# A change to a kernel

A Trainium2 kernel in raw Bass. Each change is traced through the code before it is run; then its result is given, and at the end why.

## The inputs

From the reference program:

~~~python
kernel_name = 'mk_xattn_ffn_d2_seqx_r4_0efcf5'
~~~

The reference program's inputs, by name, type and shape:

~~~text
x: float32 [4, 1024, 256]
ctx_512: float32 [4, 77, 128]
L0_xattn_Wq: float32 [256, 256]
L0_xattn_bq: float32 [256]
L0_xattn_Wk: float32 [128, 256]
L0_xattn_bk: float32 [256]
L0_xattn_Wv: float32 [128, 256]
L0_xattn_bv: float32 [256]
L0_xattn_Wo: float32 [256, 256]
L0_xattn_bo: float32 [256]
L0_ffn_wg: float32 [256, 8]
L0_ffn_w1: float32 [8, 256, 512]
L0_ffn_w3: float32 [8, 256, 512]
L0_ffn_w2: float32 [8, 512, 256]
L1_xattn_Wq: float32 [256, 256]
L1_xattn_Wkv: float32 [512, 128]
L1_xattn_Wo: float32 [256, 256]
L1_ffn_router_W: float32 [256, 15]
L1_ffn_router_b: float32 [15]
L1_ffn_sW1: float32 [256, 256]
L1_ffn_sb1: float32 [256]
L1_ffn_sW2: float32 [256, 256]
L1_ffn_sb2: float32 [256]
L1_ffn_eW1: float32 [15, 256, 256]
L1_ffn_eb1: float32 [15, 256]
L1_ffn_eW2: float32 [15, 256, 256]
L1_ffn_eb2: float32 [15, 256]
~~~

## The kernel

This version passes the check below. Parts that the changes do not touch are left out, as marked.

~~~python
from contextlib import ExitStack
import concourse.bass as bass
from concourse import mybir
ALU = mybir.AluOpType
ACT = mybir.ActivationFunctionType
F32 = mybir.dt.float32
F32R = mybir.dt.float32r
I32 = mybir.dt.int32
BF16 = mybir.dt.bfloat16
AX_X = mybir.AxisListType.X
P = 128
BATCH, SEQ, D = 4, 1024, 256
TOK = BATCH * SEQ
NT = TOK // P
GT = 4
GN = GT * P
NG = TOK // GN
DC = D // P
KV, CTX = 77, 128
H, DH = 16, 16
HC = H // DC
EPS = 1e-5
E0, CAP, HID0 = 8, 1024, 512
E1, TOP, HID1 = 15, 3, 256
BANK = 512
class Sem:
    def __init__(self, handle):
        self.handle, self.value = handle, 0
    def mark(self, by):
        self.value += by
        return (self, self.value)
class Lane:
    def __init__(self):
        self.steps, self.seen = [], {}
    def wait(self, *marks):
        for m in marks:
            if m is not None and self.seen.get(m[0], 0) < m[1]:
                self.seen[m[0]] = m[1]
                self.steps.append(lambda eng, m=m: eng.wait_ge(m[0].handle, m[1]))
    def do(self, call, sem=None, by=1):
        if sem is None:
            self.steps.append(call)
            return None
        self.steps.append(lambda eng: call(eng).then_inc(sem.handle, by))
        return sem.mark(by)
    def play(self, eng):
        for s in self.steps:
            s(eng)
class Banks:
    def __init__(self, tensors):
        self.tensors, self.free, self.n = tensors, [None] * len(tensors), 0
    def take(self):
        i = self.n % len(self.tensors)
        self.n += 1
        return i, self.tensors[i], self.free[i]
    def release(self, i, mark):
        self.free[i] = mark
def interleave(*streams):
    live = [[g, n] for g, n in streams]
    while live:
        for item in list(live):
            for _ in range(item[1]):
                try:
                    next(item[0])
                except StopIteration:
                    live.remove(item)
                    break
def f(ap):
    return ap.bitcast(F32)
def build(nc, A, out):
    pe, act, dve, pool, sp = (Lane() for _ in range(5))
    ctx = ExitStack()
    names = {}
    def sem(name):
        if name not in names:
            names[name] = Sem(ctx.enter_context(nc.semaphore("s_" + name)))
        return names[name]
    def sb(stack, name, shape, dt=F32):
        return stack.enter_context(nc.sbuf_tensor(name, shape, dt))
    with ctx:
        bank = [ctx.enter_context(nc.psum_tensor(f"bank{i}", [P, BANK], F32)) for i in range(8)]
        x_sb = sb(ctx, "x_sb", [P, NT, D])
        ident = sb(ctx, "ident", [P, P])
        neg_half = sb(ctx, "neg_half", [P, GT])
        phase_end = sem("phase_end")
        s_const = sem("const")
        zero = pool.do(lambda e: e.memset(ident[:, :], 0.0), s_const)
        pool.wait(zero)
        pool.do(lambda e: e.affine_select(out=ident[:, :], in_=ident[:, :], compare_op=ALU.not_equal, fill=1.0,
                                          base=0, pattern=[[-1, P]], channel_multiplier=1), s_const)
        const_done = pool.do(lambda e: e.memset(neg_half[:, :], -0.5), s_const)
        x_in = A["x"].rearrange("b (t p) d -> p (b t) d", p=P)
        x_ready = []
        for g in range(NG):
            x_ready.append([sp.do(lambda e, g=g: e.dma_start(x_sb[:, g * GT:(g + 1) * GT, :],
                                                             x_in[:, g * GT:(g + 1) * GT, :]), sem(f"x_io{g}"), 16)])
        def end_phase():
            for lane in (pe, act, dve, pool, sp):
                lane.do(lambda e: e.drain(), phase_end)
            for lane in (pe, act, dve, pool, sp):
                lane.wait((phase_end, phase_end.value))
        def split_weights(stack, name, source, shape, stage, arrived):
            hi, lo = sb(stack, name + "_hi", shape, F32R), sb(stack, name + "_lo", shape, F32R)
            pool.wait(arrived)
            m = pool.do(lambda e: e.tensor_copy(hi[:], stage), sem("weights"))
            pool.wait(m)
            m = pool.do(lambda e: e.tensor_tensor(lo[:], stage, f(hi[:]), ALU.subtract), sem("weights"))
            return hi, lo, m
        def matmul3(o, w_hi, w_lo, x_hi, x_lo, first, last, done=None):
            pe.do(lambda e: e.matmul(o, w_hi, x_hi, start=first, stop=False))
            pe.do(lambda e: e.matmul(o, w_lo, x_hi, start=False, stop=False))
            return pe.do(lambda e: e.matmul(o, w_hi, x_lo, start=False, stop=last), done)
        def layernorm(g, tmp, xn, ready, free):
            b = g % 2
            stats, mv, rstd = tmp
            dve.wait(*ready)
            for j in range(GT):
                m = dve.do(lambda e, j=j: e.bn_stats(stats[:, b, j, :], x_sb[:, g * GT + j, :]), sem("ln_stats"))
            dve.wait(m)
            for j in range(GT):
                m = dve.do(lambda e, j=j: e.bn_aggr(mv[:, b, j, :], stats[:, b, j, :]), sem("ln_stats"))
            dve.wait(m)
            m = dve.do(lambda e: e.tensor_scalar(rstd[:, b, 0, :], mv[:, b, :, 1], EPS, None, ALU.add), sem("ln_var"))
            pool.wait(m, const_done)
            m = pool.do(lambda e: e.tensor_tensor(rstd[:, b, 1, :], rstd[:, b, 0, :], neg_half[:, :], ALU.pow),
                        sem("ln_rstd"))
            dve.wait(m, *free)
            for j in range(GT):
                m = dve.do(lambda e, j=j: e.tensor_scalar(xn[:, j, :], x_sb[:, g * GT + j, :], mv[:, b, j, 0:1],
                                                          rstd[:, b, 1, j:j + 1], ALU.subtract, ALU.mult),
                           sem("ln_out"))
            return m
        def transpose_split(banks, src, src_ready, hi, lo, free, what):
            marks = []
            for c in range(DC):
                i, w, bank_free = banks.take()
                pe.wait(bank_free, src_ready, const_done)
                for j in range(GT):
                    m = pe.do(lambda e, w=w, c=c, j=j: e.transpose(w[:, j * P:(j + 1) * P],
                                                                   src[:, j, c * P:(c + 1) * P], ident[:, :]),
                              sem(what + "_T") if j == GT - 1 else None)
                act.wait(m, *free)
                m = act.do(lambda e, w=w, c=c: e.activation(hi[:, c, :], w[:, :], ACT.Copy), sem(what + "_hi"))
                dve.wait(m, *free)
                m = dve.do(lambda e, w=w, c=c: e.tensor_tensor(lo[:, c, :], w[:, :], f(hi[:, c, :]), ALU.subtract),
                           sem(what + "_lo"))
                banks.release(i, m)
                marks.append(m)
                yield
            return marks[-1]
        def attention(L, wq_d, wk_d, wv_d, wo_d, bq_d, bk_d, bv_d, bo_d, xr):
            st = ExitStack()
            with st:
# ... lines 154 to 165 left out
                with ExitStack() as s2:
# ... lines 167 to 175 left out
                    bvb = sb(s2, n + "bvb", [KV, D])
                    def load(dst, src, name):
                        return sp.do(lambda e: e.dma_start(dst, src), sem("attn_in_" + name), 16)
                    ctx_in = load(ctx_sb[:], A["ctx_512"].rearrange("b s c -> s b c"), "ctx")
# ... lines 180 to 204 left out
                    for part, (hi, lo), arrived in ((0, (wq_hi, wq_lo), wq_in), (1, (wo_hi, wo_lo), wo_in)):
                        src = stage[:, part * DC:(part + 1) * DC, :]
                        pool.wait(arrived)
                        m = pool.do(lambda e, hi=hi, src=src: e.tensor_copy(hi[:], src), sem("attn_w"))
                        pool.wait(m)
# ... lines 210 to 271 left out
                xn = sb(st, n + "xn", [P, GT, D])
# ... lines 273 to 286 left out
                M = {}
                def mark(what, g):
                    return M.get((what, g))
                def front(g):
# ... lines 291 to 295 left out
                    for m_ in range(DC):
                        i, w, bf = work.take()
                        pe.wait(bf, M["xT", g], w_done)
                        for c in range(DC):
                            ws = slice(m_ * P, (m_ + 1) * P)
# ... lines 301 to 313 left out
                    dst = qaug[g % 2]
                    sp.wait(M["q", g], mark("s_p", g - 2))
                    s_q = sem(f"attn_qaug{g % 2}")
                    for r in range(4):
# ... lines 318 to 347 left out
                    work.release(i, m)
                    sp.wait(m)
                    M["qaug", g] = sp.do(lambda e, dst=dst: e.dma_start(
                        f(dst[96:96 + H, :, :, :]).rearrange("p m r t -> p (m r) t"),
# ... lines 352 to 411 left out
                for g in range(NG + 1):
# ... lines 413 to 419 left out
                    if g > 0 and g < NG:
                        bk = back(g - 1)
                        for _ in range(GT):
                            next(bk)
                        streams[0] = (bk, 1)
                    interleave(*streams)
                end_phase()
            return [[M["x", g]] for g in range(NG)]
        def experts_swiglu(xr):
            st = ExitStack()
            with st:
                n = "e0_"
                xn = sb(st, n + "xn", [P, NT, D])
                gate = sb(st, n + "gate", [P, NT, E0])
                s_gate = sem(n + "gate")
                with ExitStack() as s2:
                    work = Banks([bank[i] for i in range(3)])
                    ln_tmp = (sb(s2, n + "stats", [P, 2, GT, 6]), sb(s2, n + "mv", [P, 2, GT, 2]),
                              sb(s2, n + "rstd", [P, 2, 2, GT]))
                    xT = [sb(s2, n + f"xT{i}", [P, DC, GN]) for i in range(2)]
                    wg = sb(s2, n + "wg", [P, DC, E0])
                    lg = sb(s2, n + "lg", [P, NT, E0])
                    pr = sb(s2, n + "pr", [P, NT, E0])
                    red = sb(s2, n + "red", [P, 3, NT])
                    wg_in = sp.do(lambda e: e.dma_start(wg[:], A["L0_ffn_wg"].rearrange("(c p) n -> p c n", p=P)),
                                  sem(n + "wg"), 16)
                    logits = bank[7]
                    xT_used = [None, None]
                    for g in range(NG):
                        ln = layernorm(g, ln_tmp, xn[:, g * GT:(g + 1) * GT, :], xr[g], [])
                        for c in range(DC):
                            i, w, bf = work.take()
                            pe.wait(bf, ln)
                            for j in range(GT):
                                m = pe.do(lambda e, w=w, g=g, c=c, j=j: e.transpose(
                                    w[:, j * P:(j + 1) * P], xn[:, g * GT + j, c * P:(c + 1) * P], ident[:, :]),
                                    sem(n + "xT_p") if j == GT - 1 else None)
                            act.wait(m, xT_used[g % 2])
                            m = act.do(lambda e, w=w, g=g, c=c: e.activation(xT[g % 2][:, c, :], w[:, :], ACT.Copy),
                                       sem(n + "xT"))
                            work.release(i, m)
# ... lines 461 to 467 left out
                        xT_used[g % 2] = m
                    def bc(k):
                        return red[:, k, :].rearrange("p (t o) -> p t o", o=1).broadcast_to([P, NT, E0])
                    lgv = logits[:, 0:NT * E0].rearrange("p (t e) -> p t e", e=E0)
                    dve.wait(m)
                    m = dve.do(lambda e: e.tensor_reduce(red[:, 0, :], lgv, AX_X, ALU.max), s_gate)
                    dve.wait(m)
                    m = dve.do(lambda e: e.tensor_tensor(lg[:], lgv, bc(0), ALU.subtract), s_gate)
                    act.wait(m)
                    m = act.do(lambda e: e.activation(lg[:], lg[:], ACT.Exp), sem(n + "exp"))
                    dve.wait(m)
                    m = dve.do(lambda e: e.tensor_reduce(red[:, 1, :], lg[:], AX_X, ALU.add), s_gate)
                    dve.wait(m)
                    m = dve.do(lambda e: e.reciprocal(red[:, 2, :], red[:, 1, :]), s_gate)
                    dve.wait(m)
                    m = dve.do(lambda e: e.tensor_tensor(
                        pr[:].rearrange("p t e -> p e t"), lg[:].rearrange("p t e -> p e t"),
                        red[:, 2, :].rearrange("p (o t) -> p o t", o=1).broadcast_to([P, E0, NT]), ALU.mult), s_gate)
                    select_tokens(s2, n, pr, gate, m)
                    end_phase()
                ffn_blocks(st, n, xn, gate)
                end_phase()
        NCH = P // E0
        CHT = NT // NCH
        CHN = CHT * P
        def select_tokens(s2, n, pr, gate, ready):
            s = sem(n + "sel")
            cb = Banks([bank[3], bank[4]])
            prc = sb(s2, n + "prc", [P, CHT, E0, NCH])
            prT = sb(s2, n + "prT", [P, CHN])
            junk = sb(s2, n + "junk", [P, CHN])
            cnt = sb(s2, n + "cnt", [P, 2])
            cand = sb(s2, n + "cand", [P, 2], I32)
            flip = sb(s2, n + "flip", [P, 1], I32)
            bits = sb(s2, n + "bits", [P, 31], I32)
            same = sb(s2, n + "same", [P, E0, NCH])
            before = sb(s2, n + "before", [P, E0, NCH])
            eq = sb(s2, n + "eq", [P, CHN])
            gt = sb(s2, n + "gt", [P, CHN])
            rank = sb(s2, n + "rank", [P, CHN])
            zeros = sb(s2, n + "zeros", [P, CHN])
            tot = sb(s2, n + "tot", [P, 4])
# ... lines 510 to 523 left out
            same2, before2 = same[:].rearrange("p e c -> p (e c)"), before[:].rearrange("p e c -> p (e c)")
            dve.wait(ready)
            m = dve.do(lambda e: e.tensor_copy(prc[:].rearrange("p j e c -> p e c j"),
                                               pr[:].rearrange("p (c j) e -> p e c j", j=CHT)), s)
# ... lines 528 to 532 left out
                          sem(n + "selp"))
# ... lines 534 to 545 left out
                          sem(n + "selp"))
# ... lines 547 to 566 left out
                       sem(n + "selp"))
            dve.wait(m)
            m = dve.do(lambda e: e.tensor_tensor_scan(rank[:], eq[:], zeros[:], 0.0, ALU.add, ALU.add), s)
            dve.wait(m1)
            m2 = dve.do(lambda e, w=w: e.tensor_copy(tot[:, 2:4], w[:, 0:2]), s)
            cb.release(i, m2)
            dve.wait(m2)
            m = dve.do(lambda e: e.tensor_tensor(tot[:, 0:1], tot[:, 2:3], tot[:, 3:4], ALU.add), s)
            dve.wait(m)
            m = dve.do(lambda e: e.tensor_scalar(rank[:], rank[:], tot[:, 0:1], float(CAP), ALU.add, ALU.is_le), s)
            dve.wait(m)
            m = dve.do(lambda e: e.tensor_tensor(eq[:], eq[:], rank[:], ALU.mult), s)
            dve.wait(m)
            m = dve.do(lambda e: e.tensor_tensor(gt[:], gt[:], eq[:], ALU.add), s)
            dve.wait(m)
            m = dve.do(lambda e: e.tensor_tensor(prT[:], prT[:], gt[:], ALU.mult), s)
            pe.wait(m)
            i, w, bf = cb.take()
            pe.wait(bf)
            for j in range(CHT):
                m = pe.do(lambda e, w=w, j=j: e.transpose(w[:, j * P:(j + 1) * P], prT[:, j * P:(j + 1) * P],
                                                          ident[:, :]), sem(n + "selp"))
            dve.wait(m)
            m = dve.do(lambda e, w=w: e.tensor_copy(gate[:].rearrange("p (c j) e -> p j e c", j=CHT),
                                                    w[:, 0:CHN].rearrange("p (j e c) -> p j e c", j=CHT, e=E0)), s)
            cb.release(i, m)
        def ffn_blocks(st, n, xn, gate):
            tb, ab, yb = Banks(bank[0:2]), Banks(bank[2:6]), Banks(bank[6:8])
            HCH = HID0 // P
            xs = sb(st, n + "xs", [P, GT, D])
            xT = [(sb(st, n + f"xs_hi{i}", [P, DC, GN], F32R), sb(st, n + f"xs_lo{i}", [P, DC, GN], F32R))
                  for i in range(2)]
            hT = (sb(st, n + "h_hi", [P, HCH, GN], F32R), sb(st, n + "h_lo", [P, HCH, GN], F32R))
            silu = [sb(st, n + f"silu{i}", [P, GN]) for i in range(2)]
            h32 = [sb(st, n + f"h32_{i}", [P, GN]) for i in range(2)]
            cols = (DC * HID0, DC * HID0, HCH * D)
            stage = sb(st, n + "stage", [P, sum(cols)])
            wts = [(sb(st, n + f"w_hi{i}", [P, sum(cols)], F32R), sb(st, n + f"w_lo{i}", [P, sum(cols)], F32R))
                   for i in range(2)]
            M = {}
            def mark(*k):
                return M.get(k)
            def weights(e):
                at = 0
                for k, name in enumerate(("w1", "w3", "w2")):
                    src = A["L0_ffn_" + name][e].rearrange("(c p) n -> p c n", p=P)
                    dst = stage[:, at:at + cols[k]].rearrange("p (c n) -> p c n", c=src.shape[1])
                    sp.wait(mark("w", e - 1, k))
                    arrived = sp.do(lambda q, dst=dst, src=src: q.dma_start(dst, src), sem(n + "stage" + name), 16)
                    hi, lo = (t[:, at:at + cols[k]] for t in wts[e % 2])
                    raw = stage[:, at:at + cols[k]]
                    pool.wait(arrived, mark("y_p", (e - 1) * NG - 1))
                    m = pool.do(lambda q, hi=hi, raw=raw: q.tensor_copy(hi, raw), sem(n + "w"))
                    pool.wait(m)
                    M["w", e, k] = pool.do(lambda q, hi=hi, lo=lo, raw=raw: q.tensor_tensor(lo, raw, f(hi),
                                                                                           ALU.subtract), sem(n + "w"))
                    at += cols[k]
            def wview(e, k, part):
                at = sum(cols[:k])
                return wts[e % 2][part][:, at:at + cols[k]].rearrange("p (c n) -> p c n", n=HID0 if k < 2 else D)
            def load(i):
                e, g = divmod(i, NG)
                for j in range(GT):
                    t = g * GT + j
                    dve.wait(mark("xT", i - 1))
                    m = dve.do(lambda q, t=t, j=j: q.tensor_scalar(xs[:, j, :], xn[:, t, :], gate[:, t, e:e + 1], None,
                                                                   ALU.mult), sem(n + "xs"))
                m = yield from transpose_split(tb, xs, m, xT[i % 2][0], xT[i % 2][1], [mark("h_p", i - 2)], n + "x")
                M["xT", i] = m
            def hidden(i):
                e = i // NG
                x_hi, x_lo = xT[i % 2]
                for m_ in range(HCH):
                    ia, wa, fa = ab.take()
                    ib, wb, fb = ab.take()
                    ws = slice(m_ * P, (m_ + 1) * P)
                    pe.wait(M["xT", i], M["w", e, 1])
                    for k, w, bf in ((0, wa, fa), (1, wb, fb)):
                        pe.wait(bf)
                        for c in range(DC):
                            m = matmul3(w[:, :], wview(e, k, 0)[:, c, ws], wview(e, k, 1)[:, c, ws], x_hi[:, c, :],
                                        x_lo[:, c, :], c == 0, c == DC - 1, sem(n + "h_p"))
                        if k == 0:
                            act.wait(m, mark("h32", i, m_ - 2) if m_ > 1 else mark("h32", i - 1, m_ + HCH - 2))
                            ms = act.do(lambda q, w=w, m_=m_: q.activation(silu[m_ % 2][:], w[:, :], ACT.Silu),
                                        sem(n + "silu"))
                            ab.release(ia, ms)
                    M["h_p", i] = m
                    dve.wait(m, ms, mark("h_hi", i, m_ - 2) if m_ > 1 else mark("h_hi", i - 1, m_ + HCH - 2))
                    m = dve.do(lambda q, w=wb, m_=m_: q.tensor_tensor(h32[m_ % 2][:], silu[m_ % 2][:], w[:, :],
                                                                     ALU.mult), sem(n + "h32"))
                    ab.release(ib, m)
                    M["h32", i, m_] = m
                    act.wait(m, mark("y_p", i - 1))
                    m = act.do(lambda q, m_=m_: q.activation(hT[0][:, m_, :], h32[m_ % 2][:], ACT.Copy),
                               sem(n + "h_hi"))
                    M["h_hi", i, m_] = m
                    dve.wait(m, mark("y_p", i - 1))
                    m = dve.do(lambda q, m_=m_: q.tensor_tensor(hT[1][:, m_, :], h32[m_ % 2][:],
                                                               f(hT[0][:, m_, :]), ALU.subtract), sem(n + "h_lo"))
                    M["h", i] = m
                    yield
            def output(i):
                e, g = divmod(i, NG)
                for j in range(GT):
                    iy, w, bf = yb.take()
                    ts = slice(j * P, (j + 1) * P)
                    pe.wait(bf, M["h", i], M["w", e, 2])
                    for c in range(HCH):
                        m = matmul3(w[:, 0:D], hT[0][:, c, ts], hT[1][:, c, ts], wview(e, 2, 0)[:, c, :],
                                    wview(e, 2, 1)[:, c, :], c == 0, c == HCH - 1, sem(n + "y_p"))
                    M["y_p", i] = m
                    xt = x_sb[:, g * GT + j, :]
                    dve.wait(m, mark("x", i - 1))
                    m = dve.do(lambda q, w=w, xt=xt: q.tensor_tensor(xt, w[:, 0:D], xt, ALU.add), sem(n + "x"))
                    yb.release(iy, m)
                    M["x", i] = m
                    yield
            NB = E0 * NG
            weights(0)
            interleave((load(0), 1))
            for i in range(NB):
                if i % NG == 1 and i // NG + 1 < E0:
                    weights(i // NG + 1)
                interleave((hidden(i), 1), *([(load(i + 1), 1)] if i + 1 < NB else []))
                interleave((output(i), 1))
        def experts_relu(xr):
            st = ExitStack()
            with st:
                n = "e1_"
                NE = E1 + 1
                cw = sb(st, n + "cw", [P, NT, NE])
                cwT = sb(st, n + "cwT", [NE, NT, P])
                b2 = sb(st, n + "b2", [NE, D])
                b1 = sb(st, n + "b1", [P, NE, HID1 // P])
# ... lines 702 to 710 left out
                with ExitStack() as s2:
# ... lines 712 to 714 left out
                    xn = sb(s2, n + "xn", [P, GT, D])
# ... lines 716 to 718 left out
                    lg = sb(s2, n + "lg", [P, NT, E1])
                    pr = sb(s2, n + "pr", [P, NT, E1])
                    red = sb(s2, n + "red", [P, 3, NT])
                    top8 = sb(s2, n + "top8", [P, NT, 8])
                    eq = sb(s2, n + "eq", [P, NT, E1])
                    gt = sb(s2, n + "gt", [P, NT, E1])
                    rank = sb(s2, n + "rank", [P, NT * E1])
# ... lines 726 to 734 left out
                    for g in range(NG):
                        ln = layernorm(g, ln_tmp, xn, xr[g], [xT_p])
                        for c in range(DC):
                            i, w, bf = work.take()
                            pe.wait(bf, ln)
                            for j in range(GT):
                                m = pe.do(lambda e, w=w, c=c, j=j: e.transpose(
# ... lines 742 to 765 left out
                    s = sem(n + "route")
                    def bc(a, e=E1):
                        return a.rearrange("p (t o) -> p t o", o=1).broadcast_to([P, NT, e])
                    def step(fn, *marks):
                        dve.wait(*(marks or (last[0],)))
                        last[0] = dve.do(fn, s)
# ... lines 772 to 824 left out
                HCH = HID1 // P
# ... lines 826 to 832 left out
                M = {}
                def mark(*k):
                    return M.get(k)
                def weights(e):
                    at = 0
                    for k, (name, sname) in enumerate((("eW1", "sW1"), ("eW2", "sW2"))):
                        src = (A["L1_ffn_" + name][e] if e < E1 else A["L1_ffn_" + sname]).rearrange(
                            "(c p) n -> p c n", p=P)
                        raw = stage[:, at:at + cols[k]]
                        sp.wait(mark("w", e - 1, k))
                        arrived = sp.do(lambda q, raw=raw, src=src: q.dma_start(
                            raw.rearrange("p (c n) -> p c n", c=src.shape[1]), src), sem(n + "stage" + name), 16)
                        hi, lo = (t[:, at:at + cols[k]] for t in wts[e % 2])
                        pool.wait(arrived, mark("y_p", (e - 1) * NG - 1))
                        m = pool.do(lambda q, hi=hi, raw=raw: q.tensor_copy(hi, raw), sem(n + "w"))
                        pool.wait(m)
                        M["w", e, k] = pool.do(lambda q, hi=hi, lo=lo, raw=raw: q.tensor_tensor(
                            lo, raw, f(hi), ALU.subtract), sem(n + "w"))
                        at += cols[k]
                def wview(e, k, part):
                    at = sum(cols[:k])
                    return wts[e % 2][part][:, at:at + cols[k]].rearrange("p (c n) -> p c n", c=2)
                def hidden(i):
                    e, g = divmod(i, NG)
                    x_hi, x_lo = xT[g]
                    for m_ in range(HCH):
                        ia, w, bf = ab.take()
                        ws = slice(m_ * P, (m_ + 1) * P)
                        pe.wait(bf, xT_done[g], M["w", e, 0])
                        for c in range(DC):
                            m = matmul3(w[:, :], wview(e, 0, 0)[:, c, ws], wview(e, 0, 1)[:, c, ws], x_hi[:, c, :],
                                        x_lo[:, c, :], c == 0, c == DC - 1, sem(n + "h_p"))
                        act.wait(m, mark("h_lo", i - 1, m_), *b1_in)
                        m = act.do(lambda q, w=w, m_=m_, e=e: q.activation(h32[m_][:], w[:, :], ACT.Relu,
                                                                         bias=b1[:, e, m_:m_ + 1]), sem(n + "h32"))
                        ab.release(ia, m)
                        act.wait(m, mark("y_p", i - 2))
                        m = act.do(lambda q, m_=m_: q.activation(hT[i % 2][0][:, m_, :], h32[m_][:], ACT.Copy),
                                   sem(n + "h_hi"))
                        dve.wait(m)
                        m = dve.do(lambda q, m_=m_: q.tensor_tensor(hT[i % 2][1][:, m_, :], h32[m_][:],
                                                                   f(hT[i % 2][0][:, m_, :]), ALU.subtract),
                                   sem(n + "h_lo"))
                        M["h_lo", i, m_] = m
                        M["h", i] = m
                        yield
                def output(i):
                    e, g = divmod(i, NG)
                    h_hi, h_lo = hT[i % 2]
                    for j in range(GT):
                        iy, w, bf = yb.take()
                        ts = slice(j * P, (j + 1) * P)
                        pe.wait(bf, M["h", i], M["w", e, 1])
                        for c in range(HCH):
                            m = matmul3(w[:, 0:D], h_hi[:, c, ts], h_lo[:, c, ts], wview(e, 1, 0)[:, c, :],
                                        wview(e, 1, 1)[:, c, :], c == 0, c == HCH - 1, sem(n + "y_p"))
                        M["y_p", i] = m
                        t = g * GT + j
                        dve.wait(m, mark("x", i - 1))
                        m = dve.do(lambda q, w=w, t=t: q.scalar_tensor_tensor(
                            out=x_sb[:, t, :], in0=w[:, 0:D], scalar=cw[:, t, e:e + 1], in1=x_sb[:, t, :],
                            op0=ALU.mult, op1=ALU.add), sem(n + "x"))
                        yb.release(iy, m)
                        M["x", i] = m
                        if j % 2:
                            yield
                    if e == NE - 1:
                        store_group(g, m)
                NB = NE * NG
# ... lines 902 to 907 left out
        out_v = out.rearrange("b (t p) d -> p (b t) d", p=P)
        def store_group(g, ready):
            sp.wait(ready)
            stored.append(sp.do(lambda e: e.dma_start(out_v[:, g * GT:(g + 1) * GT, :],
                                                      x_sb[:, g * GT:(g + 1) * GT, :]), sem(f"x_io{g}"), 16))
        xr = attention(0, A["L0_xattn_Wq"], A["L0_xattn_Wk"], A["L0_xattn_Wv"], A["L0_xattn_Wo"], A["L0_xattn_bq"],
                       A["L0_xattn_bk"], A["L0_xattn_bv"], A["L0_xattn_bo"], x_ready)
        experts_swiglu(xr)
        xr = attention(1, A["L1_WqT"], A["L1_WkT"], A["L1_WvT"], A["L1_WoT"], None, None, None, None,
                       [[] for _ in range(NG)])
        experts_relu(xr)
        sp.wait(*stored)
        block = ctx.enter_context(nc.Block())
        @block.sync
        def _(eng):
            sp.play(eng)
        @block.gpsimd
        def _(eng):
            pool.play(eng)
        @block.scalar
        def _(eng):
            act.play(eng)
        @block.vector
        def _(eng):
            dve.play(eng)
        @block.tensor
        def _(eng):
            pe.play(eng)
_DIRECT = ["x", "ctx_512", "L0_xattn_Wq", "L0_xattn_bq", "L0_xattn_Wk", "L0_xattn_bk", "L0_xattn_Wv", "L0_xattn_bv",
# ... lines 937 to 939 left out
def kernel(**inputs):
# ... lines 941 to 953 left out
    for name, a in laid.items():
        arrays[f"in_{name}"] = np.ascontiguousarray(a)
        aps[name] = nc.dram_tensor(f"in_{name}", a.shape, mybir.dt.from_np(a.dtype), kind="ExternalInput").ap()
    out = nc.dram_tensor("out_x", (BATCH, SEQ, D), F32, kind="ExternalOutput").ap()
# ... lines 958 to 961 left out
~~~

## The check

Each version is built for the chip and then run in the instruction-level simulator with its race detector on. The run must end, and the outputs must be finite and agree with the reference within bounds. A version can fail by a data race, a semaphore race, a deadlock, NaN or inf, wrong values, a read of memory that it has not written, or a refusal by the build. The simulator fills memory that was never written with NaN and refuses most reads of bytes that still belong to an earlier tile.

## Change 1, to the kernel above

~~~diff
--- before.py
+++ after.py
@@ -83,6 +83,8 @@
         ident = sb(ctx, "ident", [P, P])
         neg_half = sb(ctx, "neg_half", [P, GT])
         phase_end = sem("phase_end")
+        xn_d = nc.dram_tensor("xn_scratch", (TOK, D), F32, kind="Internal").ap()
+        acc_d = nc.dram_tensor("acc_scratch", (TOK, D), F32, kind="Internal").ap()
         s_const = sem("const")
         zero = pool.do(lambda e: e.memset(ident[:, :], 0.0), s_const)
         pool.wait(zero)
@@ -94,6 +96,8 @@
         for g in range(NG):
             x_ready.append([sp.do(lambda e, g=g: e.dma_start(x_sb[:, g * GT:(g + 1) * GT, :],
                                                              x_in[:, g * GT:(g + 1) * GT, :]), sem(f"x_io{g}"), 16)])
+        def rows(d):
+            return d.rearrange("(t p) d -> p t d", p=P)
         def end_phase():
             for lane in (pe, act, dve, pool, sp):
                 lane.do(lambda e: e.drain(), phase_end)
@@ -429,11 +433,12 @@
             st = ExitStack()
             with st:
                 n = "e0_"
-                xn = sb(st, n + "xn", [P, NT, D])
-                gate = sb(st, n + "gate", [P, NT, E0])
-                s_gate = sem(n + "gate")
+                score = sb(st, n + "score", [P, NT, E0])
+                slot = sb(st, n + "slot", [P, NT, E0])
+                acc_in = []
                 with ExitStack() as s2:
                     work = Banks([bank[i] for i in range(3)])
+                    xn = sb(s2, n + "xn", [P, NT, D])
                     ln_tmp = (sb(s2, n + "stats", [P, 2, GT, 6]), sb(s2, n + "mv", [P, 2, GT, 2]),
                               sb(s2, n + "rstd", [P, 2, 2, GT]))
                     xT = [sb(s2, n + f"xT{i}", [P, DC, GN]) for i in range(2)]
@@ -441,12 +446,20 @@
                     lg = sb(s2, n + "lg", [P, NT, E0])
                     pr = sb(s2, n + "pr", [P, NT, E0])
                     red = sb(s2, n + "red", [P, 3, NT])
+                    s_gate = sem(n + "gate")
                     wg_in = sp.do(lambda e: e.dma_start(wg[:], A["L0_ffn_wg"].rearrange("(c p) n -> p c n", p=P)),
                                   sem(n + "wg"), 16)
                     logits = bank[7]
                     xT_used = [None, None]
                     for g in range(NG):
-                        ln = layernorm(g, ln_tmp, xn[:, g * GT:(g + 1) * GT, :], xr[g], [])
+                        ts = slice(g * GT, (g + 1) * GT)
+                        sp.wait(*xr[g])
+                        acc_in.append(sp.do(lambda e, ts=ts: e.dma_start(rows(acc_d)[:, ts, :], x_sb[:, ts, :]),
+                                            sem(f"x_io{g}"), 16))
+                        ln = layernorm(g, ln_tmp, xn[:, ts, :], xr[g], [])
+                        sp.wait(ln)
+                        xn_out = sp.do(lambda e, ts=ts: e.dma_start(rows(xn_d)[:, ts, :], xn[:, ts, :]),
+                                       sem("xn_out"), 16)
                         for c in range(DC):
                             i, w, bf = work.take()
                             pe.wait(bf, ln)
@@ -480,17 +493,15 @@
                     dve.wait(m)
                     m = dve.do(lambda e: e.reciprocal(red[:, 2, :], red[:, 1, :]), s_gate)
                     dve.wait(m)
-                    m = dve.do(lambda e: e.tensor_tensor(
-                        pr[:].rearrange("p t e -> p e t"), lg[:].rearrange("p t e -> p e t"),
-                        red[:, 2, :].rearrange("p (o t) -> p o t", o=1).broadcast_to([P, E0, NT]), ALU.mult), s_gate)
-                    select_tokens(s2, n, pr, gate, m)
+                    m = dve.do(lambda e: e.tensor_tensor(pr[:], lg[:], bc(2), ALU.mult), s_gate)
+                    select_tokens(s2, n, pr, score, slot, m)
                     end_phase()
-                ffn_blocks(st, n, xn, gate)
+                ffn_blocks(st, n, score, slot, xn_out, acc_in)
                 end_phase()
         NCH = P // E0
         CHT = NT // NCH
         CHN = CHT * P
-        def select_tokens(s2, n, pr, gate, ready):
+        def select_tokens(s2, n, pr, score, slot, ready):
             s = sem(n + "sel")
             cb = Banks([bank[3], bank[4]])
             prc = sb(s2, n + "prc", [P, CHT, E0, NCH])
@@ -579,33 +590,130 @@
             dve.wait(m)
             m = dve.do(lambda e: e.tensor_tensor(gt[:], gt[:], eq[:], ALU.add), s)
             dve.wait(m)
-            m = dve.do(lambda e: e.tensor_tensor(prT[:], prT[:], gt[:], ALU.mult), s)
+            m = dve.do(lambda e: e.tensor_tensor_scan(rank[:], gt[:], zeros[:], 0.0, ALU.add, ALU.add), s)
             pe.wait(m)
             i, w, bf = cb.take()
             pe.wait(bf)
-            for j in range(CHT):
-                m = pe.do(lambda e, w=w, j=j: e.transpose(w[:, j * P:(j + 1) * P], prT[:, j * P:(j + 1) * P],
-                                                          ident[:, :]), sem(n + "selp"))
-            dve.wait(m)
-            m = dve.do(lambda e, w=w: e.tensor_copy(gate[:].rearrange("p (c j) e -> p j e c", j=CHT),
-                                                    w[:, 0:CHN].rearrange("p (j e c) -> p j e c", j=CHT, e=E0)), s)
-            cb.release(i, m)
-        def ffn_blocks(st, n, xn, gate):
-            tb, ab, yb = Banks(bank[0:2]), Banks(bank[2:6]), Banks(bank[6:8])
+            m1 = pe.do(lambda e, w=w: e.matmul(w[:, 0:1], before2, rank[:, CHN - 1:CHN], start=True, stop=True),
+                       sem(n + "selp"))
+            m = dve.do(lambda e: e.tensor_tensor(prT[:], prT[:], gt[:], ALU.mult), s)
+            dve.wait(m1)
+            m2 = dve.do(lambda e, w=w: e.tensor_copy(tot[:, 0:1], w[:, 0:1]), s)
+            cb.release(i, m2)
+            dve.wait(m2)
+            m2 = dve.do(lambda e: e.scalar_tensor_tensor(out=rank[:], in0=rank[:], scalar=tot[:, 0:1], in1=gt[:],
+                                                         op0=ALU.add, op1=ALU.mult), s)
+            for src, dst, off, done in ((prT, score, 0.0, m), (rank, slot, -1.0, m2)):
+                i, w, bf = cb.take()
+                pe.wait(bf, done)
+                for j in range(CHT):
+                    m = pe.do(lambda e, w=w, j=j, src=src: e.transpose(w[:, j * P:(j + 1) * P],
+                                                                       src[:, j * P:(j + 1) * P], ident[:, :]),
+                              sem(n + "selp"))
+                dve.wait(m)
+                m = dve.do(lambda e, w=w, dst=dst, off=off: e.tensor_scalar(
+                    dst[:].rearrange("p (c j) e -> p j e c", j=CHT),
+                    w[:, 0:CHN].rearrange("p (j e c) -> p j e c", j=CHT, e=E0), off, None, ALU.add), s)
+                cb.release(i, m)
+        def ffn_blocks(st, n, score, slot, xn_out, acc_in):
+            tb, ab, yb, lb = Banks(bank[0:2]), Banks(bank[2:5]), Banks(bank[5:7]), Banks(bank[7:8])
             HCH = HID0 // P
+            ST = CAP // P
+            NBE = ST // GT
+            NB = E0 * NBE
+            LT = 8
+            xg = [sb(st, n + f"xg{i}", [P, GT, D]) for i in range(2)]
             xs = sb(st, n + "xs", [P, GT, D])
             xT = [(sb(st, n + f"xs_hi{i}", [P, DC, GN], F32R), sb(st, n + f"xs_lo{i}", [P, DC, GN], F32R))
                   for i in range(2)]
-            hT = (sb(st, n + "h_hi", [P, HCH, GN], F32R), sb(st, n + "h_lo", [P, HCH, GN], F32R))
+            hT = [(sb(st, n + f"h_hi{i}", [P, HCH, GN], F32R), sb(st, n + f"h_lo{i}", [P, HCH, GN], F32R))
+                  for i in range(2)]
             silu = [sb(st, n + f"silu{i}", [P, GN]) for i in range(2)]
             h32 = [sb(st, n + f"h32_{i}", [P, GN]) for i in range(2)]
+            y_sb = [sb(st, n + f"y{i}", [P, GT, D]) for i in range(2)]
             cols = (DC * HID0, DC * HID0, HCH * D)
             stage = sb(st, n + "stage", [P, sum(cols)])
             wts = [(sb(st, n + f"w_hi{i}", [P, sum(cols)], F32R), sb(st, n + f"w_lo{i}", [P, sum(cols)], F32R))
                    for i in range(2)]
+            iota_row = sb(st, n + "iota_row", [P, P])
+            tok_id = sb(st, n + "tok_id", [P, NT])
+            slot_i = sb(st, n + "slot_i", [P, NT, E0], I32)
+            slot_col = sb(st, n + "slot_col", [P, NT, E0], I32)
+            slot_row = sb(st, n + "slot_row", [P, NT, E0], I32)
+            in_col = sb(st, n + "in_col", [P, NT, ST])
+            score_hi = sb(st, n + "score_hi", [P, NT], F32R)
+            score_lo = sb(st, n + "score_lo", [P, NT])
+            payload = sb(st, n + "payload", [P, NT, 3, ST], F32R)
+            in_row = [sb(st, n + f"in_row{i}", [P, LT, P], F32R) for i in range(2)]
+            ids = sb(st, n + "ids", [P, E0, ST], I32)
+            weight = sb(st, n + "weight", [P, E0, ST])
             M = {}
             def mark(*k):
                 return M.get(k)
+            s_iota = sem(n + "iota")
+            pool.do(lambda q: q.iota(iota_row[:], [[1, P]], base=0, channel_multiplier=0,
+                                     allow_small_or_imprecise_dtypes=True), s_iota)
+            iota_done = pool.do(lambda q: q.iota(tok_id[:], [[P, NT]], base=0, channel_multiplier=1,
+                                                 allow_small_or_imprecise_dtypes=True), s_iota)
+            s_list = sem(n + "list")
+            m = dve.do(lambda q: q.tensor_copy(slot_i[:], slot[:]), s_list)
+            dve.wait(m)
+            dve.do(lambda q: q.tensor_scalar(slot_row[:], slot_i[:], P - 1, None, ALU.bitwise_and), s_list)
+            slots_done = dve.do(lambda q: q.tensor_scalar(slot_col[:], slot_i[:], 7, None, ALU.arith_shift_right),
+                                s_list)
+            def over_cols(a):
+                return a.rearrange("p (t o) -> p t o", o=1).broadcast_to([P, NT, ST])
+            def lists(e):
+                dve.wait(slots_done, iota_done, mark("list_p", e - 1))
+                m = dve.do(lambda q: q.tensor_tensor(
+                    in_col[:], over_cols(slot_col[:, :, e]),
+                    iota_row[:, 0:ST].rearrange("p (o a) -> p o a", o=1).broadcast_to([P, NT, ST]), ALU.is_equal),
+                    s_list)
+                m = dve.do(lambda q: q.tensor_copy(score_hi[:], score[:, :, e]), s_list)
+                dve.wait(m)
+                m = dve.do(lambda q: q.tensor_tensor(score_lo[:], score[:, :, e], f(score_hi[:]), ALU.subtract),
+                           s_list)
+                dve.wait(m)
+                for k, v in enumerate((tok_id[:], f(score_hi[:]), score_lo[:])):
+                    m = dve.do(lambda q, k=k, v=v: q.tensor_tensor(payload[:, :, k, :], in_col[:], over_cols(v),
+                                                                   ALU.mult), s_list)
+                yield
+                il, w, bf = lb.take()
+                for s0 in range(0, NT, LT):
+                    b = s0 // LT % 2
+                    dve.wait(mark("in_row_p", b))
+                    m = dve.do(lambda q, s0=s0, b=b: q.tensor_tensor(
+                        in_row[b][:], slot_row[:, s0:s0 + LT, e].rearrange("p (t o) -> p t o", o=1)
+                        .broadcast_to([P, LT, P]),
+                        iota_row[:].rearrange("p (o r) -> p o r", o=1).broadcast_to([P, LT, P]), ALU.is_equal),
+                        s_list)
+                    pe.wait(bf, m)
+                    for t in range(s0, s0 + LT):
+                        m = pe.do(lambda q, w=w, t=t, s0=s0, b=b: q.matmul(
+                            w[:, 0:3 * ST], in_row[b][:, t - s0, :], payload[:, t, :, :].rearrange("p k a -> p (k a)"),
+                            start=(t == 0), stop=(t == NT - 1)), sem(n + "list_p"))
+                    M["in_row_p", b] = m
+                    yield
+                M["list_p", e] = m
+                dve.wait(m)
+                M["ids", e] = dve.do(lambda q, w=w: q.tensor_copy(ids[:, e, :], w[:, 0:ST]), s_list)
+                m = dve.do(lambda q, w=w: q.tensor_copy(weight[:, e, :], w[:, ST:2 * ST]), s_list)
+                dve.wait(m)
+                m = dve.do(lambda q, w=w: q.tensor_tensor(weight[:, e, :], w[:, 2 * ST:3 * ST], weight[:, e, :],
+                                                          ALU.add), s_list)
+                M["weight", e] = m
+                lb.release(il, m)
+                yield
+            def gather(i):
+                e, half = divmod(i, NBE)
+                pool.wait(xn_out, M["ids", e], mark("xs", i - 2))
+                for j in range(GT):
+                    a = half * GT + j
+                    m = pool.do(lambda q, j=j, a=a: q.indirect_dma_start(
+                        out=xg[i % 2][:, j, :], out_offset=None, in_=xn_d,
+                        in_offset=bass.IndirectOffsetOnAxis(ap=ids[:, e, a:a + 1], axis=0)),
+                        sem(n + f"gather{i % 2}"), 16)
+                M["xg", i] = m
             def weights(e):
                 at = 0
                 for k, name in enumerate(("w1", "w3", "w2")):
@@ -615,34 +723,36 @@
                     arrived = sp.do(lambda q, dst=dst, src=src: q.dma_start(dst, src), sem(n + "stage" + name), 16)
                     hi, lo = (t[:, at:at + cols[k]] for t in wts[e % 2])
                     raw = stage[:, at:at + cols[k]]
-                    pool.wait(arrived, mark("y_p", (e - 1) * NG - 1))
+                    pool.wait(arrived, mark("y_p", (e - 1) * NBE - 1))
                     m = pool.do(lambda q, hi=hi, raw=raw: q.tensor_copy(hi, raw), sem(n + "w"))
                     pool.wait(m)
                     M["w", e, k] = pool.do(lambda q, hi=hi, lo=lo, raw=raw: q.tensor_tensor(lo, raw, f(hi),
                                                                                            ALU.subtract), sem(n + "w"))
                     at += cols[k]
+                    yield
             def wview(e, k, part):
                 at = sum(cols[:k])
                 return wts[e % 2][part][:, at:at + cols[k]].rearrange("p (c n) -> p c n", n=HID0 if k < 2 else D)
             def load(i):
-                e, g = divmod(i, NG)
+                e, half = divmod(i, NBE)
+                dve.wait(M["xg", i], M["weight", e], mark("xT", i - 1))
                 for j in range(GT):
-                    t = g * GT + j
-                    dve.wait(mark("xT", i - 1))
-                    m = dve.do(lambda q, t=t, j=j: q.tensor_scalar(xs[:, j, :], xn[:, t, :], gate[:, t, e:e + 1], None,
-                                                                   ALU.mult), sem(n + "xs"))
+                    m = dve.do(lambda q, j=j: q.tensor_scalar(xs[:, j, :], xg[i % 2][:, j, :],
+                                                              weight[:, e, half * GT + j:half * GT + j + 1], None,
+                                                              ALU.mult), sem(n + "xs"))
+                M["xs", i] = m
                 m = yield from transpose_split(tb, xs, m, xT[i % 2][0], xT[i % 2][1], [mark("h_p", i - 2)], n + "x")
                 M["xT", i] = m
             def hidden(i):
-                e = i // NG
+                e = i // NBE
                 x_hi, x_lo = xT[i % 2]
+                h_hi, h_lo = hT[i % 2]
                 for m_ in range(HCH):
                     ia, wa, fa = ab.take()
                     ib, wb, fb = ab.take()
                     ws = slice(m_ * P, (m_ + 1) * P)
-                    pe.wait(M["xT", i], M["w", e, 1])
                     for k, w, bf in ((0, wa, fa), (1, wb, fb)):
-                        pe.wait(bf)
+                        pe.wait(bf, M["xT", i], M["w", e, k])
                         for c in range(DC):
                             m = matmul3(w[:, :], wview(e, k, 0)[:, c, ws], wview(e, k, 1)[:, c, ws], x_hi[:, c, :],
                                         x_lo[:, c, :], c == 0, c == DC - 1, sem(n + "h_p"))
@@ -657,39 +767,69 @@
                                                                      ALU.mult), sem(n + "h32"))
                     ab.release(ib, m)
                     M["h32", i, m_] = m
-                    act.wait(m, mark("y_p", i - 1))
-                    m = act.do(lambda q, m_=m_: q.activation(hT[0][:, m_, :], h32[m_ % 2][:], ACT.Copy),
+                    act.wait(m, mark("y_p", i - 2))
+                    m = act.do(lambda q, m_=m_: q.activation(h_hi[:, m_, :], h32[m_ % 2][:], ACT.Copy),
                                sem(n + "h_hi"))
                     M["h_hi", i, m_] = m
-                    dve.wait(m, mark("y_p", i - 1))
-                    m = dve.do(lambda q, m_=m_: q.tensor_tensor(hT[1][:, m_, :], h32[m_ % 2][:],
-                                                               f(hT[0][:, m_, :]), ALU.subtract), sem(n + "h_lo"))
+                    dve.wait(m)
+                    m = dve.do(lambda q, m_=m_: q.tensor_tensor(h_lo[:, m_, :], h32[m_ % 2][:],
+                                                               f(h_hi[:, m_, :]), ALU.subtract), sem(n + "h_lo"))
                     M["h", i] = m
                     yield
             def output(i):
-                e, g = divmod(i, NG)
+                e, half = divmod(i, NBE)
+                h_hi, h_lo = hT[i % 2]
                 for j in range(GT):
                     iy, w, bf = yb.take()
                     ts = slice(j * P, (j + 1) * P)
                     pe.wait(bf, M["h", i], M["w", e, 2])
                     for c in range(HCH):
-                        m = matmul3(w[:, 0:D], hT[0][:, c, ts], hT[1][:, c, ts], wview(e, 2, 0)[:, c, :],
+                        m = matmul3(w[:, 0:D], h_hi[:, c, ts], h_lo[:, c, ts], wview(e, 2, 0)[:, c, :],
                                     wview(e, 2, 1)[:, c, :], c == 0, c == HCH - 1, sem(n + "y_p"))
                     M["y_p", i] = m
-                    xt = x_sb[:, g * GT + j, :]
-                    dve.wait(m, mark("x", i - 1))
-                    m = dve.do(lambda q, w=w, xt=xt: q.tensor_tensor(xt, w[:, 0:D], xt, ALU.add), sem(n + "x"))
+                    act.wait(m, mark("scatter", i - 2))
+                    m = act.do(lambda q, w=w, j=j: q.activation(y_sb[i % 2][:, j, :], w[:, 0:D], ACT.Copy),
+                               sem(n + "y"))
                     yb.release(iy, m)
-                    M["x", i] = m
+                    M["y", i, j] = m
                     yield
-            NB = E0 * NG
-            weights(0)
+            def scatter(i):
+                e, half = divmod(i, NBE)
+                pool.wait(*acc_in, mark("scatter", e * NBE - 1), mark("scatter", e * NBE - 2))
+                for j in range(GT):
+                    a = half * GT + j
+                    pool.wait(M["y", i, j])
+                    m = pool.do(lambda q, j=j, a=a: q.indirect_dma_start(
+                        out=acc_d, out_offset=bass.IndirectOffsetOnAxis(ap=ids[:, e, a:a + 1], axis=0),
+                        in_=y_sb[i % 2][:, j, :], in_offset=None, compute_op=ALU.add), sem(n + f"scatter{i % 2}"), 16)
+                M["scatter", i] = m
+            interleave((lists(0), 1), (weights(0), 1))
+            gather(0)
             interleave((load(0), 1))
-            for i in range(NB):
-                if i % NG == 1 and i // NG + 1 < E0:
-                    weights(i // NG + 1)
-                interleave((hidden(i), 1), *([(load(i + 1), 1)] if i + 1 < NB else []))
-                interleave((output(i), 1))
+            gather(1)
+            for i in range(NB + 1):
+                if i > 1:
+                    scatter(i - 2)
+                if 0 < i < NB - 1:
+                    gather(i + 1)
+                streams = []
+                if i < NB:
+                    streams.append((hidden(i), 1))
+                if i > 0:
+                    streams.append((output(i - 1), 1))
+                if i + 1 < NB:
+                    streams.append((load(i + 1), 1))
+                if i < NB and i % NBE == 0 and i // NBE + 1 < E0:
+                    streams.append((lists(i // NBE + 1), 2))
+                interleave(*streams)
+                if i < NB and i % NBE == 0 and i // NBE + 1 < E0:
+                    interleave((weights(i // NBE + 1), 1))
+            scatter(NB - 1)
+            for g in range(NG):
+                ts = slice(g * GT, (g + 1) * GT)
+                sp.wait(M["scatter", NB - 1], M["scatter", NB - 2])
+                x_back.append([sp.do(lambda q, ts=ts: q.dma_start(x_sb[:, ts, :], rows(acc_d)[:, ts, :]),
+                                     sem(f"x_io{g}"), 16)])
         def experts_relu(xr):
             st = ExitStack()
             with st:
@@ -912,9 +1052,10 @@
                                                       x_sb[:, g * GT:(g + 1) * GT, :]), sem(f"x_io{g}"), 16))
         xr = attention(0, A["L0_xattn_Wq"], A["L0_xattn_Wk"], A["L0_xattn_Wv"], A["L0_xattn_Wo"], A["L0_xattn_bq"],
                        A["L0_xattn_bk"], A["L0_xattn_bv"], A["L0_xattn_bo"], x_ready)
+        x_back = []
         experts_swiglu(xr)
         xr = attention(1, A["L1_WqT"], A["L1_WkT"], A["L1_WvT"], A["L1_WoT"], None, None, None, None,
-                       [[] for _ in range(NG)])
+                       x_back)
         experts_relu(xr)
         sp.wait(*stored)
         block = ctx.enter_context(nc.Block())
~~~

### Trace

**1. Hunks.**
- `xn_scratch` and `acc_scratch` are added in DRAM, [4096, 256] each, with a `rows` view.
- `experts_swiglu`: `xn` moves into `s2`. `score` and `slot` replace `gate`. Per group there is a DMA of `x_sb` to `acc_d` on `x_io{g}` and of `xn` to `xn_d` on `xn_out`. `pr` uses `bc(2)`.
- `select_tokens`: a scan for ranks, a `before2` matmul, and two transpose passes on banks 3 and 4.
- `ffn_blocks`: banks split 2/3/2/1; doubled `hT`, `xg`, `y_sb`; token lists; gathers and scatter-adds; `weights` a generator; a skewed loop.
- `x_sb` is reloaded and its marks go to attention 1 through `x_back`.

**2. Slots.** NT=32, NCH=16, CHT=2, CHN=256. `rank` becomes the inclusive scan of `gt`, after `dve.wait(m)` on the add that wrote `gt`. PE waits for the scan, and the matmul reads `rank[:, 255:256]`. The in-place update of `rank` comes after `dve.wait(m1)` and `dve.wait(m2)`, so both the PE read and the copy into `tot` are done. `(rank + tot) * gt` gives 1..1024 for chosen entries and 0 otherwise; offset -1.0 gives 0..1023 or -1. Where `before` is filled is left out; its use in the old tie rank, an inclusive scan plus an offset compared with `CAP`, fits strictly earlier chunks of the same expert. The pass tuple holds `m` and `m2` before the loop reassigns `m`. Each bank is taken with its free mark, and `scalar_tensor_tensor` has operands at the same start partition.

**3. Does `xn` in freed memory race with its outgoing DMAs?** `end_phase` waits on engine drains, not on `xn_out`. The Trainium skill's DMA page makes the completion semaphore the ordering, so the reads may still be in flight. `xn` is the first tensor of `s2`, 32*256*4 = 32 KiB, directly above `score` and `slot`. With stack-wise reuse, `ffn_blocks` lays there `xg` 8 KiB, `xs` 4, `xT` 16, then the first 4 KiB of `h_hi0`. `stage`, `iota_row` and `slot_i` lie beyond those 32 KiB.
Writers in the range: `gather(0)` follows `pool.wait(xn_out, ...)`. `xs` follows `M["xg", 0]`. `xT` follows transposes of `xs`, and `h_hi0` follows matmuls on `xT`. Every overlapping writer is behind `xn_out`. This closes given a stack placement, which the nested contexts suggest but no line states.

**4. `xn_out` and `x_io` counts.** Eight DMAs share `xn_out`, and the only wait is for 8*16 = 128, the full total, so no mixture of partial completions can pass it. `x_io{g}` reads 16 after the input, 32 after the accumulator copy, 48 after the reload, 64 after the store. The copy waits for `xr[g]`, which descends from the first load. `pool.wait(*acc_in, ...)` orders all eight copies before any scatter.

**5. Lists.** `tok_id` = t*128+p matches `rows`. `slot >> 7` gives columns 0..7 and -1 stays -1, so an unchosen token has zero payload even though its row is 127. Each matmul adds [128 tokens, 128 rows] times 24 columns; `start` is true only at t=0, alone in bank 7. Ids up to 4095 need 12 significant bits. The Trainium skill does not give the F32R width; the high/low split of weights elsewhere suggests a reduced one, which leaves a small doubt. Score is carried as high plus low.
Buffers b run 0,1,0,1; the third trip waits `in_row_p` of the first. `lists(1)` waits `list_p` 0 before rewriting `payload`. Bank 7 is released after the last `weight` read. That addition has one PSUM input and one SBUF input, legal on VectorE.

**6. Gathers.** ST=8, NBE=2, NB=16. `gather(0)` and `gather(1)` precede the loop; trips 1..14 issue 2..15. Gather 2 rewrites `xg[0]` after `mark("xs", 0)`, set by `load(0)`. Gather 15 waits `xs` 13, emitted in trip 12. Each parity semaphore has four DMAs in flight and is awaited at 64 more; the next four start only after a consumer saw that total.

**7. Hidden and output.** `ab` has three banks: first (0,1), then (2,0), then (1,2). The second pair's bank 0 carries the SiLU release from the first. In trip i, `hidden(i)` writes `hT[i%2]` after `y_p` i-2, complete from trip i-1, while `output(i-1)` reads the other pair. `weights(2)` follows trip 2's streams and waits `y_p` 1, emitted there, before rewriting `wts[0]`. `hidden(2)` needs weights 1, emitted after trip 0. At trip 16 the only stream is `output(15)`.

**8. Scatter-adds.** `scatter(0)` runs on Pool in trip 2 with `y` from trip 1. `output(2)` rewrites `y_sb[0]` in trip 3 after scatter 0. Do accumulations collide? The skill's DMA page warns that another write between an accumulate's read and write is lost, and that indices must be unique in one DMA. For expert e, the waits on scatters 2e-1 and 2e-2 separate experts. Inside an expert, eight DMAs may overlap, but slots 0..1023 name distinct tokens, so their 1 KiB rows are disjoint. The address ranges are dynamic; by actual rows no race exists. A tie-safe selection of exactly `CAP` fills every slot, leaving no padding duplicate of token 0.

**9. Deadlock.** Pool in trip i: scatter i-2, gather i+1, perhaps weights. Each scatter needs output from trip i-1; each gather needs older `xs` and lists. Trip 2's weights wait on `output(1)`, whose ACT copies need no later Pool item. In the middle, trip 8's `output(7)` needs scatter 5, emitted in trip 7. No cycle appears.

**10. Reload.** SP waits scatters 14 and 15 before overwriting `x_sb`; those imply `acc_in` finished. Attention 1 receives one mark per group, in the form `x_ready` had for attention 0. Its left-out `front` and `back` lines cannot be examined here.

**11. Space.** `x_sb` 32 KiB, score/slot 2, `xg` 8, `xs` 4, `xT` 16, `hT` 32, silu/h32 8, `y` 8, stage 12, weights 48 make 170; lists and constants add about 17, giving 187 KiB of about 208. It fits.

**12. Weighing.** No certain fault was found. The riskiest access is the in-flight read of freed `xn`, closed by `pool.wait(xn_out, M["ids", e], ...)` for every overlapping writer. Next are the overlapping scatter-adds, closed by unique slots and the expert-to-expert waits. Residual doubt rests on placement, F32R width and how dynamic rows are judged. The forecast is a pass.

Verdict before the run: it passes the check (chance of passing: 80 in 100).

### Result

The version passed the check.

## Why change 1 passed

A near version failed with a data race:

~~~text
RaceCondition: Single-core race (core 0)
READ(e0_w_hi0) without proper synchronization with prior op WRITE(e0_w_hi0) which is Pool instruction #139, but this READ is only synchronized with Pool instructions through #121.
Prior Instruction I-800 :  PL TensorCopy wait:S[s_e0_y_p]>=28 out=[dt.float32r@e0_w_hi0_set+2048:[[3072, 128], [1, 1024]]] in=[dt.float32@e0_stage_set+2048:[[3072, 128], [1, 1024]]]  update:S[s_e0_w]++1
[cut]
~~~

From that version to this one:

~~~diff
--- before.py
+++ after.py
@@ -822,6 +822,7 @@
                 if i < NB and i % NBE == 0 and i // NBE + 1 < E0:
                     streams.append((lists(i // NBE + 1), 2))
-                    streams.append((weights(i // NBE + 1), 1))
                 interleave(*streams)
+                if i < NB and i % NBE == 0 and i // NBE + 1 < E0:
+                    interleave((weights(i // NBE + 1), 1))
             scatter(NB - 1)
             for g in range(NG):
~~~

The near version broke at the reuse of a weight buffer. `weights(e)` waits `mark("y_p", (e - 1) * NBE - 1)` before its copies, and `output(i)` rewrites `M["y_p", i]` after each of its four tiles, so the value captured depends on when the generator runs.

In the near version `weights(2)` was interleaved with `output(1)` in trip 2. Each tile adds 4 to `y_p` (HCH = 4), a block adds 16. At the third part, `w2`, the mark stood at 16 + 12 = 28, which is the message's `S[s_e0_y_p]>=28`. Offset 2048 is where the `w2` columns begin in `e0_w_hi0`. The fourth tile of `output(1)` still reads those columns while Pool may overwrite them. The printed part of the message does not name the reading instruction; likely it is a matmul of that tile.

Here `interleave(*streams)` finishes before `interleave((weights(i // NBE + 1), 1))` starts, so the mark is the block's last, 32. PE completes matmuls in program order (the Trainium skill, TensorE page), so that value covers every read of the old weights. `weights(1)` needs no mark: it fills the unused pair. The rule comes from the code: a wait covers only the mark held when it is emitted. The message confirms it.

The trace in hindsight. The forecast was right. Step 7 decided the real risk: "`weights(2)` follows trip 2's streams and waits `y_p` 1, emitted there". It did not say that `M["y_p", 1]` passes through 20, 24, 28 and 32, so it named the safe order without why it matters, and step 12 ranked the freed `xn` and the scatter-adds above it. The pass shows that the doubts on placement, F32R width and judged rows led to no fault in the simulator. Steps 2 and 8 leaned on left-out lines of `select_tokens` for `before` and for exactly `CAP` chosen tokens; step 3 assumed stack placement. The chip was not run.

To carry over. When a weight prefetch is interleaved with the stream that records its buffer's release, check that the mark is looked up after that stream's last tile, since a mark overwritten per tile otherwise yields a wait that is too low.
